# A change to a kernel

A Trainium2 kernel in raw Bass. Each change is traced through the code before it is run; then its result is given, and at the end why.

## The inputs

From the reference program:

~~~python
kernel_name = 'mk_xattn_ffn_d1_seqx_r4_3f722a'
~~~

The reference program's inputs, by name, type and shape:

~~~text
x: float32 [4, 512, 256]
ctx_1024: float32 [4, 512, 256]
L0_xattn_igate_kernel: float32 [768, 8]
L0_xattn_igate_bias: float32 [8]
L0_xattn_fgate_kernel: float32 [768, 8]
L0_xattn_fgate_bias: float32 [8]
L0_ffn_w_router: float32 [256, 32]
L0_ffn_w_gate: float32 [32, 256, 256]
L0_ffn_w_up: float32 [32, 256, 256]
L0_ffn_w_down: float32 [32, 256, 256]
~~~

## The kernel

This version passes the check below. Parts that the changes do not touch are left out, as marked.

~~~python
from contextlib import ExitStack
import concourse.bass as bass
from concourse import mybir
ALU = mybir.AluOpType
ACT = mybir.ActivationFunctionType
F32 = mybir.dt.float32
BF16 = mybir.dt.bfloat16
I32 = mybir.dt.int32
U32 = mybir.dt.uint32
AX_X = mybir.AxisListType.X
P = 128
NEG = -1.0e30
LN_EPS = 1e-5
NORM_EPS = 1e-6
def build(nc, x, ctx_in, ik, ib, fk, fb, w_router, w_gate, w_up, w_down, consts, out):
    B, S, D = x.shape
    NH = ik.shape[1]
    HD = D // NH
    H1 = HD + 1
    CH = S // P
    NT = B * CH
    G = D // P
    HG = P // HD
    E = w_gate.shape[0]
    T = B * S
    C = -(-5 * T // (4 * E))
    SLOTS = E * C
    ROW = D + 4
# ... lines 29 to 36 stand in the diff
    out_rows = out.rearrange("b s d -> (b s) d")
    out_t = out.rearrange("b (c p) d -> p (b c) d", p=P)
    with ExitStack() as stack:
        def sb(name, shape, dt=F32):
            return stack.enter_context(nc.sbuf_tensor(name, shape, dt))
        def psum(name, shape, dt=F32):
# ... lines 43 to 45 left out
        W = sb("W", [P, NSLOT, 3, G, D])
        Wflat = W[:].rearrange("p s m g d -> p s (m g d)")
        rowsX = sb("rowsX", [P, NT, ROW])
        ctxN = sb("ctxN", [P, NT, D])
# ... lines 50 to 52 left out
        xn = sb("xn", [P, 2, D])
        st1 = sb("st1", [P, NT, 6])
        mv1 = sb("mv1", [P, NT, 2])
        ve = sb("ve", [P, 4, NH * H1 + CW - H1])
        vp = sb("vp", [P, 2, NH, H1])
        carried = sb("carried", [P, NH, H1])
        hs = sb("hs", [P, 4, NH, H1])
        sq = sb("sq", [P, 2, NH, HD])
        qm = sb("qm", [P, 2, G, HG, P])
        xt = sb("xt", [P, 2, D])
        xtT = sb("xtT", [P, 2, G, P])
        base = sb("base", [P, 2, D])
# ... lines 65 to 67 left out
        chdec = sb("chdec", [P, B * G, 2])
        small = sb("small", [P, 6, 2, NH])
        st2 = sb("st2", [P, 2, 6])
        bcoef = sb("bcoef", [P, 2, 2, 2])
        gsb = sb("gsb", [P, CH * 2 * B * NH])
        logits = sb("logits", [P, CH, E])
        lwork = sb("lwork", [P, 4, CH, E])
        hot = sb("hot", [P, B, CH, E], BF16)
        hotsum = sb("hotsum", [P, E], BF16)
        hotpart = sb("hotpart", [P, E], BF16)
        rsm = sb("rsm", [P, 8, CH])
        slot = sb("slot", [P, NT], U32)
        wg_in = sb("wg_in", [P, 3 * G, 2, NH])
        wg = sb("wg", [P, 2 * G, CW])
        wr = sb("wr", [P, G, CW])
        bias = sb("bias", [2 * B * NH, 1])
# ... lines 84 to 87 left out
        ident = cst[:, 0:P]
# ... lines 89 to 91 left out
        bgmask = cst[:, o:o + B * G]; o += B * G
        rev = cst[:, o:o + E]; o += E
        tri_f = cst[:, o:o + 2 * P]; o += 2 * P
        neghalf = cst[:, o:o + 2 * NH]; o += 2 * NH
        assert o == NC
        tri, ones = cstb[:, 0:P], cstb[:, P:2 * P]
        R = B * NH
# ... lines 99 to 111 left out
        ext = cut(2 * D).rearrange("p (e r) -> p e r", e=2)
        ebase = cut(4 * D).rearrange("p (e r) -> p e r", e=4)
        eout = cut(4 * D).rearrange("p (e r) -> p e r", e=4)
        extT = cut(2 * G * CW).rearrange("p (e g c) -> p e g c", e=2, g=G)
        esil = cut(2 * G * C).rearrange("p (e g c) -> p e g c", e=2, g=G)
        ehT = cut(2 * G * C).rearrange("p (e g c) -> p e g c", e=2, g=G)
        pq = psum("pq", [P, 4, 512])
        pown = psum("pown", [P, 512])
        pearly = psum("pearly", [P, 512])
        pstate = psum("pstate", [P, 512])
        pmisc = psum("pmisc", [P, 512])
# ... lines 123 to 130 stand in the diff
        cst_in, par_in, par_in2 = sem("cst_in"), sem("par_in"), sem("par_in2")
        w_in = [sem(f"w_in{s}") for s in range(NSLOT)]
        init_set, init_out = sem("init_set"), sem("init_out")
        cstb_set, ones_set = sem("cstb_set"), sem("ones_set")
        ln1_ready, xn_ready, tr1_ready, qk_copied = sem("ln1_ready"), sem("xn_ready"), sem("tr1_ready"), sem("qk_copied")
        rstd1_ready = sem("rstd1_ready")
# ... lines 137 to 141 left out
        m_ready, m_in = sem("m_ready"), [sem(f"m_in{b}") for b in range(B)]
        tokT_done, tok_ready, chsel_ready, chdec_done, chdec_ready = (
            sem("tokT_done"), sem("tok_ready"), sem("chsel_ready"), sem("chdec_done"), sem("chdec_ready"))
        mb_raw, mb_ready = sem("mb_raw"), sem("mb_ready")
        ve_ready, vp_ready = sem("ve_ready"), sem("vp_ready")
        scores_done, exp_done, c_ready = sem("scores_done"), sem("exp_done"), sem("c_ready")
        own_done, early_done, state_done, state_ready = (
            sem("own_done"), sem("early_done"), sem("state_done"), sem("state_ready"))
        fresh_ready, carried_ready, hs_ready = sem("fresh_ready"), sem("carried_ready"), sem("hs_ready")
        sq_ready, z_ready, r_ready = sem("sq_ready"), sem("z_ready"), sem("r_ready")
        norm_step, var_ready, rstd_ready, xt_ready = (
            sem("norm_step"), sem("var_ready"), sem("rstd_ready"), sem("xt_ready"))
        base_ready = sem("base_ready")
        base_out = [sem(f"base_out{i}") for i in range(2)]
        xtT_done, xtT_ready, log_done, log_ready = sem("xtT_done"), sem("xtT_ready"), sem("log_done"), sem("log_ready")
        route_step, lexp_in, lexp_ready, hot_ready, cnt_done, slot_ready = (
            sem("route_step"), sem("lexp_in"), sem("lexp_ready"), sem("hot_ready"), sem("cnt_done"), sem("slot_ready"))
        cnt_read = sem("cnt_read")
        rows_out = sem("rows_out")
# ... lines 161 to 164 left out
        idset, e_pad = sem("idset"), sem("e_pad")
        zeros_set, wg_ready = sem("zeros_set"), sem("wg_ready")
        qm_in = [sem(f"qm_in{i}") for i in range(2)]
        coef_ready = sem("coef_ready")
# ... lines 169 to 174 left out
        def _(sp):
            for b in range(B):
                sp.dma_start(rowsX[:, b * CH:(b + 1) * CH, 0:D], x_t[:, b * CH:(b + 1) * CH, :]).then_inc(x_in[b], 16)
# ... lines 178 to 180 left out
                if b == 0:
                    with nc.allow_non_contiguous_dma(reason="small parameters"):
                        for i, kern in enumerate((ik, fk)):
                            sp.dma_start(wg_in[:, :, i, :], kern.rearrange("(a p) h -> p a h", p=P)).then_inc(par_in, 16)
            with nc.allow_non_contiguous_dma(reason="small parameters"):
                sp.wait_ge(zeros_set, 1)
                sp.dma_start(wr[:, :, 0:E], w_router.rearrange("(g p) e -> p g e", p=P)).then_inc(par_in2, 16)
                for i, bb in enumerate((ib, fb)):
                    for r in range(B):
                        lo = (i * B + r) * NH
                        sp.dma_start(bias[lo:lo + NH, :], bb.rearrange("(h a) -> h a", a=1)).then_inc(par_in2, 16)
            sp.wait_ge(init_set, 2)
            k = SLOTS // P
            sp.dma_start(xbuf.rearrange("(p k) r -> p k r", k=k),
                         xinit[:].unsqueeze(1).broadcast_to([P, k, ROW])).then_inc(init_out, 16)
# ... lines 196 to 201 left out
            def store_base(n):
                sp.wait_ge(base_ready, n + 1)
                sp.dma_start(out_t[:, n, :], base[:, n % 2, :]).then_inc(base_out[n % 2], 16)
            def spread_queries(n):
# ... lines 206 to 210 left out
                for h in range(HG):
                    r = slice(h * HD, (h + 1) * HD)
# ... lines 213 to 216 left out
            for b in range(B):
# ... lines 218 to 229 left out
            def load_rows(q):
                sp.dma_start(erow[0:C, 4 * q % NR:4 * q % NR + 4, :],
                             xbuf[4 * q * C:4 * (q + 1) * C, :].rearrange("(e c) r -> c e r", c=C)
                             ).then_inc(erow_in[q % 4], 16)
            sp.wait_ge(rows_out, 16 * NT)
            for q in range(NR // 4):
                load_rows(q)
            for e in range(E):
                if e % 4 == 3 and e // 4 + NR // 4 < E // 4:
# ... lines 239 to 241 left out
                if e + NSLOT < E:
                    sp.wait_ge(e_y, e + 1)
                    load_expert(e + NSLOT)
            for i in range(4):
                sp.wait_ge(e_stored[i], 16 * (E // 4))
        @block.gpsimd
        def _(pool):
            nc.gpsimd.memset(xinit[:], 0.0).then_inc(init_set, 1)
            pool.wait_ge(init_set, 1)
            nc.gpsimd.iota(xinit[:, D + 3:D + 4].bitcast(I32), pattern=[[0, 1]], base=T,
                           channel_multiplier=0).then_inc(init_set, 1)
            nc.gpsimd.iota(rowsX[:, :, D + 3].bitcast(I32), pattern=[[P, NT]], base=0,
                           channel_multiplier=1).then_inc(idset, 1)
            nc.gpsimd.memset(wr[:], 0.0).then_inc(zeros_set, 1)
# ... lines 256 to 259 left out
            for b in range(B):
                pool.wait_ge(ln1_ready, b + 1)
                v = mv1[:, b * CH:(b + 1) * CH, 1]
                nc.gpsimd.tensor_tensor(v, v, neghalf[:, 0:CH], ALU.pow).then_inc(rstd1_ready, 1)
            def broadcast_m(n, s):
                b, c = divmod(n, CH)
                pool.wait_ge(m_in[b], 16)
                if n >= 4:
# ... lines 268 to 274 stand in the diff
                nc.gpsimd.partition_broadcast(v, m_seq[32 * b:32 * b + 1, :, c, :], channels=P).then_inc(mb_raw, 1)
                pool.wait_ge(mb_raw, n + 1)
                nc.gpsimd.affine_select(out=v, in_=v, compare_op=ALU.is_ge, fill=NEG, base=0,
                                        pattern=[[0, NH], [1, P]], channel_multiplier=-1).then_inc(mb_ready, 1)
            def values(n):
                b, c = divmod(n, CH)
# ... lines 281 to 284 left out
                nc.gpsimd.tensor_tensor(vp[:, n_state(n) % 2],
                                        ve[:, n % 4, 0:NH * H1].rearrange("p (h d) -> p h d", h=NH), w,
                                        ALU.mult).then_inc(vp_ready, 1)
            pool.wait_ge(ones_set, 2)
            pool.wait_ge(zeros_set, 2)
# ... lines 290 to 322 stand in the diff
                if e < E:
                    pool.wait_ge(e_xt, e + 1)
                    if e >= 4:
                        pool.wait_ge(e_out, e - 3)
                    nc.gpsimd.tensor_tensor(ebase[0:C, e % 4, :], erow[0:C, e % NR, 0:D], ext[0:C, e % 2, :],
                                            ALU.add).then_inc(e_base, 1)
                d = e - 2
                if d >= 0:
                    pool.wait_ge(e_out, d + 1)
                    nc.gpsimd.indirect_dma_start(
                        out=out_rows, out_offset=bass.IndirectOffsetOnAxis(
                            ap=erow[0:C, d % NR, D + 3:D + 4].bitcast(U32), axis=0),
                        in_=eout[0:C, d % 4, :], in_offset=None, bounds_check=T - 1,
                        oob_is_err=False).then_inc(e_stored[d % 4], 16)
        @block.scalar
        def _(act):
            for n in range(NT):
                act.wait_ge(tr1_ready, n + 1)
                nc.scalar.copy(qkT[:, :, chunk(n)],
                               pq[:, n % 4, :].rearrange("p (a t) -> p a t", t=P)).then_inc(qk_copied, 1)
# ... lines 343 to 345 left out
            nc.scalar.activation(logf[0:R, :], logf[0:R, :], ACT.Exp, scale=-1.0).then_inc(act_gate, 1)
            act.wait_ge(act_gate, 2)
            nc.scalar.activation(logf[0:R, :], logf[0:R, :], ACT.Ln, bias=1.0).then_inc(softplus_ready, 1)
            act.wait_ge(args_ready, 1)
            nc.scalar.activation(args[0:3 * R, :], args[0:3 * R, :], ACT.Exp).then_inc(exps_ready, 1)
            act.wait_ge(tokT_done, 1)
            nc.scalar.copy(tok[:], pstate[:].rearrange("p (c r) -> p c r", c=CH)).then_inc(tok_ready, 1)
            act.wait_ge(tok_ready, 1)
            def values(n):
# ... lines 355 to 359 left out
                nc.scalar.copy(ve[:, n % 4, 0:NH * H1].rearrange("p (h d) -> p h d", h=NH)[:, :, 0:HD],
                               ctxN[:, n, :].rearrange("p (h d) -> p h d", h=NH)).then_inc(ve_ready, 1)
            act.wait_ge(ones_set, 1)
            def decay_of(n):
                b, c = divmod(n, CH)
                act.wait_ge(mb_ready, n + 1)
                for h in range(NH):
                    v = decay[:, n % 4, h * P:(h + 1) * P]
# ... lines 368 to 410 stand in the diff
                    act.wait_ge(e_h, e - 1)
                nc.scalar.activation(esil[:, e % 2],
                                     pq[:, e % 2, 0:G * CW].rearrange("p (g c) -> p g c", g=G)[:, :, 0:C],
                                     ACT.Silu).then_inc(e_sil, 1)
        @block.tensor
        def _(pe):
            def gates(n):
                pe.wait_ge(qk_copied, n + 1)
                for i in range(2 * G):
                    last = nc.tensor.matmul(pown[:, n * 2 * NH:n * 2 * NH + CW], qkT[:, i, chunk(n)], wg[:, i, :],
                                            start=(i == 0), stop=(i == 2 * G - 1))
                last.then_inc(gates_done, 1)
            pe.wait_ge(cst_in, 16)
            for n in range(NT):
# ... lines 425 to 429 left out
                for i in range(2 * G):
                    src = xn[:, n % 2, i * P:(i + 1) * P] if i < G else ctxN[:, n, (i - G) * P:(i - G + 1) * P]
                    last = nc.tensor.transpose(pq[:, n % 4, i * P:(i + 1) * P], src, ident)
                last.then_inc(tr1_ready, 1)
# ... lines 434 to 439 left out
            for c in range(CH):
                last = nc.tensor.transpose(pearly[0:2 * R, chunk(c)], gsb[:, c * 2 * R:(c + 1) * 2 * R], ident)
            last.then_inc(gatesT_done, 1)
            pe.wait_ge(exps_ready, 1)
            pe.wait_ge(args_ready, 2)
            for c in range(CH):
                last = nc.tensor.transpose(pstate[:, chunk(c)], args[:, chunk(c)], ident)
            last.then_inc(tokT_done, 1)
            pe.wait_ge(chsel_ready, 1)
            nc.tensor.matmul(pmisc[:, 0:2 * B * G], headrow[R:2 * R, :], gsb[R:2 * R, 0:2 * B * G],
                             start=True, stop=True).then_inc(chdec_done, 1)
            def scores(n):
                pe.wait_ge(qm_in[n % 2], 16 * HG * (n // 2 + 1))
                if n >= 2:
                    pe.wait_ge(c_ready, n - 1)
                for g in range(G):
                    last = nc.tensor.matmul(pq[:, 2 * (n % 2) + g, :], kT[:, g, chunk(n)],
                                            qm[:, n % 2, g].rearrange("p h i -> p (h i)"), start=True, stop=True)
                last.then_inc(scores_done, 1)
            def outputs(n):
                c = n % CH
                if c > 0:
                    pe.wait_ge(state_ready, n_state(n - 1))
                    if n_state(n - 1) > 1:
                        pe.wait_ge(carried_ready, n_state(n - 1) - 1)
                    for g in range(G):
                        w = HG * H1
                        last = nc.tensor.matmul(early[:, g * w:(g + 1) * w], qT[:, g, chunk(n)],
                                                state[:, n_state(n - 1) % 2, g, :], start=True, stop=True)
                    last.then_inc(early_done, 1)
                pe.wait_ge(c_ready, n + 1)
                pe.wait_ge(ve_ready, n + 1)
                if n == 0:
                    pe.wait_ge(gates_copied, 1)
                else:
                    pe.wait_ge(hs_ready, n)
                for h in range(NH):
                    last = nc.tensor.matmul(pown[:, h * H1:h * H1 + CW], decay[:, n % 4, h * P:(h + 1) * P],
                                            ve[:, n % 4, h * H1:h * H1 + CW], start=True, stop=True)
                last.then_inc(own_done, 1)
            def state_sum(n):
# ... lines 481 to 484 left out
                else:
                    pe.wait_ge(tok_ready, 1)
                w = HG * H1
                for g in range(G):
                    last = nc.tensor.matmul(pstate[:, g * w:(g + 1) * w], ctxN[:, n, g * P:(g + 1) * P],
# ... lines 490 to 535 stand in the diff
                    pe.wait_ge(e_xtT, e - 1)
                bank = (pown, pearly)[e % 2]
                v = ext[0:C, e % 2, :].rearrange("c (p g) -> c g p", g=G)
                for g in range(G):
                    last = nc.tensor.transpose(bank[:, g * C:(g + 1) * C], v[:, g, :], ident[0:C, 0:C])
                last.then_inc(e_xtT_done, 1)
            def e_gate_up(e):
# ... lines 543 to 548 left out
                for m in range(2):
                    for j in range(G):
                        o_ = pq[:, e % 2, (m * G + j) * CW:(m * G + j + 1) * CW]
                        for g in range(G):
                            w = W[:, s, m, g, :].rearrange("p (m j) -> p j m", j=G)[:, j, :]
                            last = nc.tensor.matmul(o_, w, extT[:, e % 2, g, :], start=(g == 0), stop=(g == G - 1))
                last.then_inc(e_gu, 1)
            def e_down(e):
# ... lines 557 to 559 left out
                for j in range(G):
                    last = nc.tensor.matmul(pq[0:C, 2 + e % 2, 0:D], ehT[:, e % 2, j, :], W[:, e % NSLOT, 2, j, :],
                                            start=(j == 0), stop=(j == G - 1))
                last.then_inc(e_y, 1)
            e_transpose(0)
            for e in range(E):
                if e + 1 < E:
# ... lines 567 to 570 left out
            e_down(E - 1)
        @block.vector
        def _(dve):
            V = nc.vector
            V.memset(wg[:], 0.0).then_inc(wg_ready, 1)
            V.memset(hotsum[:], 0.0).then_inc(cstb_set, 1)
            def xn_of(b):
                dve.wait_ge(rstd1_ready, b + 1)
                for n in range(b * CH, (b + 1) * CH):
                    if n >= 2:
                        dve.wait_ge(tr1_ready, n - 1)
                    V.tensor_scalar(xn[:, n % 2, :], rowsX[:, n, 0:D], mv1[:, n, 0:1], mv1[:, n, 1:2],
                                    ALU.subtract, ALU.mult).then_inc(xn_ready, 1)
            for b in range(B):
                dve.wait_ge(x_in[b], 16)
                for n in range(b * CH, (b + 1) * CH):
                    V.bn_stats(st1[:, n, :], rowsX[:, n, 0:D]).then_inc(gate_step, 1)
# ... lines 588 to 605 left out
            xn_of(B - 1)
            gs = [B * (2 * CH + 1)]
# ... lines 608 to 612 left out
            for c in range(CH):
                last = V.tensor_copy(gsb[:, c * 2 * R:(c + 1) * 2 * R].rearrange("p (g b h) -> p g b h", g=2, b=B),
                                     pgate[:, c])
            last.then_inc(gates_copied, 1)
            dve.wait_ge(gatesT_done, 1)
            dve.wait_ge(par_in2, 16 * (1 + 2 * B))
            V.tensor_scalar(gates_sb[0:2 * R, :], pearly[0:2 * R, :], bias[:, 0:1], None,
# ... lines 620 to 641 left out
            sel = gsb[R:2 * R, 0:2 * B * G].rearrange("p (g k) -> p g k", k=2)
            V.tensor_tensor(sel, bgmask[R:2 * R, :].unsqueeze(2).broadcast_to([R, B * G, 2]),
                            A[R:2 * R, 1:3, P - 1:P].rearrange("p a b -> p b a").broadcast_to([R, B * G, 2]),
                            ALU.mult).then_inc(chsel_ready, 1)
            dve.wait_ge(chdec_done, 1)
            V.tensor_copy(chdec[:], pmisc[:, 0:2 * B * G].rearrange("p (g k) -> p g k", k=2)).then_inc(chdec_ready, 1)
            dve.wait_ge(tok_ready, 1)
            dve.wait_ge(chdec_ready, 1)
            def decay_scores(n):
                dve.wait_ge(scores_done, n + 1)
                dve.wait_ge(exp_done, n + 1)
                V.scalar_tensor_tensor(out=decay[:, n % 4, :],
                                       in0=pq[:, 2 * (n % 2):2 * (n % 2) + 2, :].rearrange("p g i -> p (g i)"),
                                       scalar=float(HD) ** -0.5, in1=decay[:, n % 4, :],
                                       op0=ALU.mult, op1=ALU.mult).then_inc(c_ready, 1)
            def combine(n):
                b, c = divmod(n, CH)
                if n >= 4:
                    dve.wait_ge(norm_step, n // 2 - 1)
                ow = own.rearrange("p (h d) -> p h d", h=NH)
                if c > 0:
                    w = tok[:, c, R + b * NH:R + (b + 1) * NH].unsqueeze(2).broadcast_to([P, NH, H1])
                    dve.wait_ge(early_done, n_state(n - 1))
                    V.tensor_tensor(carried[:], early.rearrange("p (h d) -> p h d", h=NH), w,
                                    ALU.mult).then_inc(carried_ready, 1)
                    dve.wait_ge(carried_ready, n_state(n - 1))
                    dve.wait_ge(own_done, n + 1)
                    V.tensor_tensor(hs[:, n % 4], ow, carried[:], ALU.add).then_inc(hs_ready, 1)
                else:
                    dve.wait_ge(own_done, n + 1)
                    V.tensor_copy(hs[:, n % 4], ow).then_inc(hs_ready, 1)
            def normalizer(q):
                b, c = divmod(2 * q, CH)
                dve.wait_ge(hs_ready, 2 * q + 2)
                total = hs[:, 2 * (q % 2):2 * (q % 2) + 2, :, HD]
                n0 = small[:, 0]
                link(V.scalar_tensor_tensor(out=n0, in0=total, scalar=-1.0, in1=total, op0=ALU.mult, op1=ALU.max))
                link(V.tensor_tensor(n0, n0, tok[:, c:c + 2, 2 * R + b * NH:2 * R + (b + 1) * NH], ALU.max))
                link(V.tensor_scalar(n0, n0, NORM_EPS, None, ALU.add))
                link(V.tensor_tensor(n0, n0, n0, ALU.mult))
                dve.wait_ge(sq_ready, q + 1)
                link(V.tensor_reduce(small[:, 1], sq[:], AX_X, ALU.add))
                if q >= 2:
                    dve.wait_ge(r_ready, q - 1)
                V.scalar_tensor_tensor(out=small[:, 2 + q % 2], in0=n0, scalar=1e-6, in1=small[:, 1],
                                       op0=ALU.mult, op1=ALU.add).then_inc(z_ready, 1)
# ... lines 688 to 692 left out
            def update_state(n):
# ... lines 694 to 708 left out
                for g in range(G):
                    last = V.scalar_tensor_tensor(out=state[:, k % 2, g, :], in0=state[:, (k - 1) % 2, g, :],
                                                  scalar=chdec[:, b * G + g, c - 1:c], in1=fresh[:, g * w:(g + 1) * w],
                                                  op0=ALU.mult, op1=ALU.add)
                last.then_inc(state_ready, 1)
            def residual(q):
                dve.wait_ge(r_ready, q + 1)
                r = small[:, 4 + q % 2].rearrange("p c h -> p (c h)").unsqueeze(2).broadcast_to([P, 2 * NH, HD])
                hv = hs[:, 2 * (q % 2):2 * (q % 2) + 2].rearrange("p c h d -> p (c h) d")[:, :, 0:HD]
                V.tensor_tensor(hv, hv, r, ALU.mult).then_inc(norm_step, 1)
                dve.wait_ge(norm_step, q + 1)
                xv = rowsX[:, 2 * q:2 * q + 2, 0:D]
                x3 = xv.rearrange("p c (h d) -> p c h d", h=NH)
                link(V.tensor_tensor(x3, x3, hs[:, 2 * (q % 2):2 * (q % 2) + 2, :, 0:HD], ALU.add))
                V.bn_stats(st2[:, 0, :], xv[:, 0])
                link(V.bn_stats(st2[:, 1, :], xv[:, 1]))
                V.bn_aggr(rowsX[:, 2 * q, D:D + 2], st2[:, 0, :])
                link(V.bn_aggr(rowsX[:, 2 * q + 1, D:D + 2], st2[:, 1, :]))
                v = rowsX[:, 2 * q:2 * q + 2, D + 1]
                V.tensor_scalar(v, v, LN_EPS, None, ALU.add).then_inc(var_ready, 1)
            def norm_x1(q):
                dve.wait_ge(rstd_ready, q + 1)
                if q >= 1:
                    dve.wait_ge(xtT_done, 2 * q)
                for n in (2 * q, 2 * q + 1):
                    V.tensor_scalar(xt[:, n % 2, :], rowsX[:, n, 0:D], rowsX[:, n, D:D + 1],
                                    rowsX[:, n, D + 1:D + 2], ALU.subtract, ALU.mult).then_inc(xt_ready, 1)
                if q >= 2:
                    dve.wait_ge(base_ready, 2 * q - 2)
                mean, rstd = (rowsX[:, 2 * q:2 * q + 2, D + i] for i in range(2))
                V.tensor_scalar(bcoef[:, q % 2, :, 0], rstd, 1.0, None, ALU.add)
                V.scalar_tensor_tensor(out=bcoef[:, q % 2, :, 1], in0=mean, scalar=-1.0, in1=rstd,
                                       op0=ALU.mult, op1=ALU.mult).then_inc(coef_ready, 1)
            def choose(b):
                dve.wait_ge(log_ready, (b + 1) * CH)
                mx, g3, fm = rsm[:, 0, :], rsm[:, 1, :], rsm[:, 2, :]
                def wide(v):
                    return v.unsqueeze(2).broadcast_to([P, CH, E])
                link(V.tensor_reduce(mx, logits[:], AX_X, ALU.max))
                V.tensor_tensor(lwork[:, 0], logits[:], wide(mx), ALU.subtract).then_inc(lexp_in, 1)
                dve.wait_ge(lexp_in, b + 1)
                link(V.scalar_tensor_tensor(out=lwork[:, 2], in0=lwork[:, 0], scalar=0.0,
                                            in1=rev.unsqueeze(1).broadcast_to([P, CH, E]), op0=ALU.is_ge, op1=ALU.mult))
                link(V.tensor_reduce(fm, lwork[:, 2], AX_X, ALU.max))
                link(V.tensor_tensor(hot[:, b], lwork[:, 2], wide(fm), ALU.is_equal))
                V.engine_nop().then_inc(hot_ready, 1)
                dve.wait_ge(lexp_ready, b + 1)
                link(V.tensor_reduce(g3, lwork[:, 1], AX_X, ALU.add))
                link(V.reciprocal(rowsX[:, b * CH:(b + 1) * CH, D + 2], g3))
            def place(b):
                fm, pos, over, sl = (rsm[:, i, :] for i in range(2, 6))
                dve.wait_ge(cnt_done, b + 1)
                V.tensor_tensor(lwork[:, 3], cnt_ps.rearrange("p (t e) -> p t e", t=CH), hot[:, b],
                                ALU.mult).then_inc(cnt_read, 1)
                dve.wait_ge(cnt_read, b + 1)
                link(V.tensor_reduce(pos, lwork[:, 3], AX_X, ALU.add))
                link(V.tensor_scalar(over, pos, float(C), float(2 * SLOTS), ALU.is_ge, ALU.mult))
                link(V.scalar_tensor_tensor(out=sl, in0=fm, scalar=-float(C), in1=pos, op0=ALU.mult, op1=ALU.add))
                link(V.tensor_tensor(sl, sl, over, ALU.add))
                V.tensor_scalar(slot[:, b * CH:(b + 1) * CH], sl, float(E * C), None, ALU.add).then_inc(slot_ready, 1)
                if b + 1 < B:
                    with nc.allow_low_precision(reason="counts up to 16 are exact in bfloat16"):
# ... lines 771 to 793 stand in the diff
                if e >= 2:
                    dve.wait_ge(e_xtT_done, e - 1)
                    dve.wait_ge(e_base, e - 1)
                r = erow[0:C, e % NR, :]
                V.tensor_scalar(ext[0:C, e % 2, :], r[:, 0:D], r[:, D:D + 1], r[:, D + 1:D + 2],
                                ALU.subtract, ALU.mult).then_inc(e_xt, 1)
# ... lines 800 to 805 left out
            def e_mul(e):
# ... lines 807 to 809 left out
                V.tensor_tensor(ehT[:, e % 2],
                                pq[:, e % 2, G * CW:2 * G * CW].rearrange("p (g c) -> p g c", g=G)[:, :, 0:C],
                                esil[:, e % 2], ALU.mult).then_inc(e_h, 1)
            def e_combine(e):
# ... lines 814 to 817 left out
                V.scalar_tensor_tensor(out=eout[0:C, e % 4, :], in0=pq[0:C, 2 + e % 2, 0:D],
                                       scalar=erow[0:C, e % NR, D + 2:D + 3], in1=ebase[0:C, e % 4, :],
                                       op0=ALU.mult, op1=ALU.add).then_inc(e_out, 1)
            dve.wait_ge(own_done, NT)
            V.memset(extT[:, :, :, C:CW], 0.0).then_inc(e_pad, 1)
# ... lines 823 to 825 left out
            for e in range(E):
                if e + 1 < E:
                    e_evac(e + 1)
                if e + 2 < E:
# ... lines 830 to 833 left out
            e_combine(E - 1)
_INS = ['x', 'ctx_1024', 'L0_xattn_igate_kernel', 'L0_xattn_igate_bias', 'L0_xattn_fgate_kernel',
        'L0_xattn_fgate_bias', 'L0_ffn_w_router', 'L0_ffn_w_gate', 'L0_ffn_w_up', 'L0_ffn_w_down']
def shape_constants(B, D, NH, E):
    import numpy as np
    HD = D // NH
    G, HG, H1 = D // P, P // HD, HD + 1
    R = B * NH
    p = np.arange(P)
    ident = np.eye(P)
    head = np.repeat(np.arange(HG), H1)
    blockmask = np.tile((p[:, None] // HD == head[None, :]) * HD ** -0.5, (1, G))
    r = p - R
    headrow = (r[:, None] % HG == p[None, :] // HD) * 1.0
    bgmask = (r[:, None] // HG == np.arange(B * G)[None, :]) * 1.0
    rev = np.tile(E - np.arange(E), (P, 1))
    before = (p[:, None] < p[None, :]) * 1.0
    return np.concatenate([ident, blockmask, headrow, bgmask, rev, before, np.ones((P, P)),
                           np.full((P, 2 * NH), -0.5)], axis=1).astype(np.float32)
def kernel(**inputs):
# ... lines 854 to 859 left out
    for name in _INS:
        a = _np.ascontiguousarray(inputs[name])
        arrays[f"in_{name}_dram"] = a
        args.append(nc.dram_tensor(f"in_{name}_dram", a.shape, _mybir.dt.from_np(a.dtype), kind="ExternalInput").ap())
# ... lines 864 to 866 left out
    args.append(nc.dram_tensor("in_consts_dram", c.shape, _mybir.dt.from_np(c.dtype), kind="ExternalInput").ap())
    args.append(nc.dram_tensor("out_0_dram", (b, s, d), _mybir.dt.float32, kind="ExternalOutput").ap())
# ... lines 869 to 871 left out
~~~

## The check

Each version is built for the chip and then run in the instruction-level simulator with its race detector on. The run must end, and the outputs must be finite and agree with the reference within bounds. A version can fail by a data race, a semaphore race, a deadlock, NaN or inf, wrong values, a read of memory that it has not written, or a refusal by the build. The simulator fills memory that was never written with NaN and refuses most reads of bytes that still belong to an earlier tile. The race detector takes semaphore waits and drains, with what follows from them, as order. Queue order serves between TensorE's matmuls and transposes, except in the row-tile case below; on another engine it does not order a compute instruction's write after an earlier compute instruction's read, whatever the distance. It also counts as data races, when nothing orders them, two engines on one PSUM bank and 32-partition quadrant, reads included; two matmuls from different row tiles of one tiling mode into one bank and quadrant; and two Pool instructions in which different Q7 cores both read or both write the same 16 partitions, the cores being counted from each operand's start partition. A wait on an engine's compute instruction covers its earlier compute instructions. Most reads of SBUF or PSUM bytes last written under another tensor's name are refused, padding included.

## Change 1, to the kernel above

~~~diff
--- before.py
+++ after.py
@@ -29,8 +29,7 @@
     CW = 96
     NSLOT = 11
     LAG = 5
-    ROUTED = LAG + 1
-    STEPS = NT + ROUTED + 1
+    CHOSEN = LAG + CH
     xbuf = nc.dram_tensor("xbuf", [SLOTS, ROW], F32).ap()
     x_t = x.rearrange("b (c p) d -> p (b c) d", p=P)
     ctx_t = ctx_in.rearrange("b (c p) d -> p (b c) d", p=P)
@@ -123,8 +122,10 @@
         pgate = pown[:, 0:NT * 2 * NH].rearrange("p (b c g h) -> p c g b h", b=B, c=CH, g=2)
         own = pown[:, 0:NH * H1]
         early = pearly[:, 0:NH * H1]
-        xtT_ps = pmisc[:, 0:G * P]
-        log_ps = pmisc[:, 256:256 + CW]
+        def xtT_ps(n):
+            return (pmisc if n <= NT - LAG else pq[:, n % 4])[:, 0:G * P]
+        def log_ps(n):
+            return (pmisc if n <= NT - LAG else pq[:, n % 4])[:, G * P:G * P + CW]
         cnt_ps = pmisc[:, 256 + CW:256 + CW + CH * E]
         x_in = [sem(f"x_in{b}") for b in range(B)]
         c_in = [sem(f"c_in{b}") for b in range(B)]
@@ -268,7 +269,7 @@
                     pool.wait_ge(own_done, n - 3)
                 for signal, count in ((mb_ready, n), (vp_ready, n_state(s) if s >= 0 and n > 1 else 0),
                                       (r_ready, (s - 1) // 2), (rstd_ready, (s - 2) // 2),
-                                      (rows_out, 16 * CH * ((s - 1 - ROUTED) // CH))):
+                                      (rows_out, 16 * CH * ((s - 3 - LAG) // CH))):
                     if count > 0:
                         pool.wait_ge(signal, count)
                 v = decay[:, n % 4, :].rearrange("p (h i) -> p h i", i=P)
@@ -290,33 +291,40 @@
             broadcast_m(0, 0)
             broadcast_m(1, 0)
             pool.wait_ge(tok_ready, 1)
-            for s in range(STEPS):
-                if s < NT and s % CH < CH - 1:
+            def scatter_rows(b):
+                pool.wait_ge(slot_ready, b + 1)
+                if b == 0:
+                    pool.wait_ge(init_out, 16)
+                    pool.wait_ge(idset, 1)
+                for n in range(b * CH, (b + 1) * CH):
+                    nc.gpsimd.indirect_dma_start(
+                        out=xbuf, out_offset=bass.IndirectOffsetOnAxis(ap=slot[:, n:n + 1], axis=0),
+                        in_=rowsX[:, n, :], in_offset=None, bounds_check=SLOTS - 1,
+                        oob_is_err=False).then_inc(rows_out, 16)
+            def head_scale(q):
+                pool.wait_ge(z_ready, q + 1)
+                nc.gpsimd.tensor_tensor(small[:, 4 + q % 2].rearrange("p c h -> p (c h)"),
+                                        small[:, 2 + q % 2].rearrange("p c h -> p (c h)"), neghalf,
+                                        ALU.pow).then_inc(r_ready, 1)
+            def row_scale(q):
+                pool.wait_ge(var_ready, q + 1)
+                v = rowsX[:, 2 * q:2 * q + 2, D + 1]
+                nc.gpsimd.tensor_tensor(v, v, neghalf[:, 0:2], ALU.pow).then_inc(rstd_ready, 1)
+            for s in range(NT):
+                if s % CH < CH - 1:
                     values(s)
                 if s + 2 < NT:
                     broadcast_m(s + 2, s)
-                if s >= ROUTED + CH and (s - ROUTED) % CH == 0 and (s - ROUTED) // CH <= B:
-                    b = (s - ROUTED) // CH - 1
-                    pool.wait_ge(slot_ready, b + 1)
-                    if b == 0:
-                        pool.wait_ge(init_out, 16)
-                        pool.wait_ge(idset, 1)
-                    for n in range(b * CH, (b + 1) * CH):
-                        nc.gpsimd.indirect_dma_start(
-                            out=xbuf, out_offset=bass.IndirectOffsetOnAxis(ap=slot[:, n:n + 1], axis=0),
-                            in_=rowsX[:, n, :], in_offset=None, bounds_check=SLOTS - 1,
-                            oob_is_err=False).then_inc(rows_out, 16)
-                if s % 2 == 0 and 2 <= s <= NT:
-                    q = (s - 2) // 2
-                    pool.wait_ge(z_ready, q + 1)
-                    nc.gpsimd.tensor_tensor(small[:, 4 + q % 2].rearrange("p c h -> p (c h)"),
-                                            small[:, 2 + q % 2].rearrange("p c h -> p (c h)"), neghalf,
-                                            ALU.pow).then_inc(r_ready, 1)
-                if s % 2 == 1 and 3 <= s <= NT + 1:
-                    q = (s - 3) // 2
-                    pool.wait_ge(var_ready, q + 1)
-                    v = rowsX[:, 2 * q:2 * q + 2, D + 1]
-                    nc.gpsimd.tensor_tensor(v, v, neghalf[:, 0:2], ALU.pow).then_inc(rstd_ready, 1)
+                if s >= CHOSEN + 2 and (s - CHOSEN - 2) % CH == 0:
+                    scatter_rows((s - CHOSEN - 2) // CH)
+                if s % 2 == 0 and s >= 2:
+                    head_scale((s - 2) // 2)
+                if s % 2 == 1 and s >= 3:
+                    row_scale((s - 3) // 2)
+            head_scale(NT // 2 - 1)
+            row_scale(NT // 2 - 1)
+            scatter_rows(B - 2)
+            scatter_rows(B - 1)
             for i in range(2):
                 pool.wait_ge(base_out[i], 16 * NT // 2)
             for e in range(E + 2):
@@ -368,43 +376,68 @@
                     last = nc.scalar.activation(v, v, ACT.Exp,
                                                 bias=tok[:, c, 3 * R + b * NH + h:3 * R + b * NH + h + 1])
                 last.then_inc(exp_done, 1)
+            def squares(q):
+                act.wait_ge(hs_ready, 2 * q + 2)
+                if q >= 1:
+                    act.wait_ge(z_ready, q)
+                nc.scalar.activation(sq[:], hs[:, 2 * (q % 2):2 * (q % 2) + 2, :, 0:HD], ACT.Square,
+                                     scale=float(HD) ** -0.5).then_inc(sq_ready, 1)
+            def copy_x1(n):
+                act.wait_ge(xtT_done, n + 1)
+                if n >= 2:
+                    act.wait_ge(log_done, n - 1)
+                nc.scalar.copy(xtT[:, n % 2], xtT_ps(n).rearrange("p (g t) -> p g t", g=G)).then_inc(xtT_ready, 1)
+            def base_rows(n):
+                act.wait_ge(coef_ready, n // 2 + 1)
+                if n >= 2:
+                    act.wait_ge(base_out[n % 2], 16 * (n // 2))
+                nc.scalar.activation(base[:, n % 2, :], rowsX[:, n, 0:D], ACT.Identity,
+                                     bias=bcoef[:, n // 2 % 2, n % 2, 1:2],
+                                     scale=bcoef[:, n // 2 % 2, n % 2, 0:1]).then_inc(base_ready, 1)
+            def copy_logits(n):
+                act.wait_ge(log_done, n + 1)
+                if n >= CH and n % CH == 0:
+                    act.wait_ge(hot_ready, n // CH)
+                nc.scalar.copy(logits[:, n % CH, :], log_ps(n)[:, 0:E]).then_inc(log_ready, 1)
+            def exp_logits(b):
+                act.wait_ge(lexp_in, b + 1)
+                nc.scalar.activation(lwork[:, 1], lwork[:, 0], ACT.Exp).then_inc(lexp_ready, 1)
             values(0)
             values(1)
             decay_of(0)
-            for s in range(STEPS):
+            for s in range(NT):
                 if s + 1 < NT:
                     decay_of(s + 1)
                 if s + 2 < NT:
                     values(s + 2)
-                n = s - LAG
-                if 0 <= n < NT:
-                    act.wait_ge(log_done, n + 1)
-                    if n >= CH and n % CH == 0:
-                        act.wait_ge(hot_ready, n // CH)
-                    nc.scalar.copy(logits[:, n % CH, :], log_ps[:, 0:E]).then_inc(log_ready, 1)
-                if s % 2 == 0 and 2 <= s <= NT:
-                    q = (s - 2) // 2
-                    act.wait_ge(hs_ready, 2 * q + 2)
-                    if q >= 1:
-                        act.wait_ge(z_ready, q)
-                    nc.scalar.activation(sq[:], hs[:, 2 * (q % 2):2 * (q % 2) + 2, :, 0:HD], ACT.Square,
-                                         scale=float(HD) ** -0.5).then_inc(sq_ready, 1)
-                n = s - 4
-                if 0 <= n < NT:
-                    act.wait_ge(xtT_done, n + 1)
-                    if n >= 2:
-                        act.wait_ge(log_done, n - 1)
-                    nc.scalar.copy(xtT[:, n % 2], xtT_ps.rearrange("p (g t) -> p g t", g=G)).then_inc(xtT_ready, 1)
-                    act.wait_ge(coef_ready, n // 2 + 1)
-                    if n >= 2:
-                        act.wait_ge(base_out[n % 2], 16 * (n // 2))
-                    nc.scalar.activation(base[:, n % 2, :], rowsX[:, n, 0:D], ACT.Identity,
-                                         bias=bcoef[:, n // 2 % 2, n % 2, 1:2],
-                                         scale=bcoef[:, n // 2 % 2, n % 2, 0:1]).then_inc(base_ready, 1)
-                if s >= LAG and (s - LAG) % CH == CH - 1 and (s - LAG) // CH < B:
-                    b = (s - LAG) // CH
-                    act.wait_ge(lexp_in, b + 1)
-                    nc.scalar.activation(lwork[:, 1], lwork[:, 0], ACT.Exp).then_inc(lexp_ready, 1)
+                if s >= LAG:
+                    copy_x1(s - LAG)
+                    base_rows(s - LAG)
+                if s >= CHOSEN and (s - CHOSEN) % CH == 0:
+                    exp_logits((s - CHOSEN) // CH)
+                if s % 2 == 0 and s >= 2:
+                    squares((s - 2) // 2)
+                if s >= LAG:
+                    copy_logits(s - LAG)
+            n = NT - LAG
+            copy_x1(n)
+            squares(NT // 2 - 1)
+            base_rows(n)
+            copy_logits(n)
+            copy_x1(n + 1)
+            copy_x1(n + 2)
+            exp_logits(B - 2)
+            copy_logits(n + 1)
+            copy_logits(n + 2)
+            base_rows(n + 1)
+            base_rows(n + 2)
+            copy_x1(n + 3)
+            copy_x1(n + 4)
+            copy_logits(n + 3)
+            copy_logits(n + 4)
+            exp_logits(B - 1)
+            base_rows(n + 3)
+            base_rows(n + 4)
             for e in range(E):
                 act.wait_ge(e_gu, e + 1)
                 if e >= 2:
@@ -490,46 +523,64 @@
                                             vp[:, k % 2, g * HG:(g + 1) * HG, :].rearrange("p h d -> p (h d)"),
                                             start=True, stop=True)
                 last.then_inc(state_done, 1)
-            for s in range(STEPS):
-                if s < NT:
-                    scores(s)
-                n = s - LAG
-                if 0 <= n < NT:
-                    pe.wait_ge(xtT_ready, n + 1)
-                    if n == 0:
-                        pe.wait_ge(par_in2, 16 * (1 + 2 * B))
-                    for g in range(G):
-                        last = nc.tensor.matmul(log_ps, xtT[:, n % 2, g, :], wr[:, g, :], start=(g == 0),
-                                                stop=(g == G - 1))
-                    last.then_inc(log_done, 1)
-                if s >= ROUTED + CH - 1 and (s - ROUTED) % CH == CH - 1 and (s - ROUTED) // CH < B:
-                    b = (s - ROUTED) // CH
-                    pe.wait_ge(hot_ready, b + 1)
-                    pe.wait_ge(log_ready, min(NT, s - LAG + 1))
-                    for t in range(CH):
-                        o_ = cnt_ps[:, t * E:(t + 1) * E]
-                        nc.tensor.matmul(o_, ones, hotsum[:], start=True, stop=False)
-                        for u in range(t):
-                            nc.tensor.matmul(o_, ones, hot[:, b, u, :], start=False, stop=False)
-                        last = nc.tensor.matmul(o_, tri, hot[:, b, t, :], start=False, stop=True)
-                    last.then_inc(cnt_done, 1)
-                n = s - 1
-                if 0 <= n < NT:
-                    outputs(n)
-                if s < NT and s % CH < CH - 1:
+            def router(n):
+                pe.wait_ge(xtT_ready, n + 1)
+                if n == 0:
+                    pe.wait_ge(par_in2, 16 * (1 + 2 * B))
+                for g in range(G):
+                    last = nc.tensor.matmul(log_ps(n), xtT[:, n % 2, g, :], wr[:, g, :], start=(g == 0),
+                                            stop=(g == G - 1))
+                last.then_inc(log_done, 1)
+            def counts(b):
+                pe.wait_ge(hot_ready, b + 1)
+                for t in range(CH):
+                    o_ = cnt_ps[:, t * E:(t + 1) * E]
+                    nc.tensor.matmul(o_, ones, hotsum[:], start=True, stop=False)
+                    for u in range(t):
+                        nc.tensor.matmul(o_, ones, hot[:, b, u, :], start=False, stop=False)
+                    last = nc.tensor.matmul(o_, tri, hot[:, b, t, :], start=False, stop=True)
+                last.then_inc(cnt_done, 1)
+            def transpose_x1(n):
+                pe.wait_ge(xt_ready, n + 1)
+                if n == 0:
+                    pe.wait_ge(chdec_ready, 1)
+                for g in range(G):
+                    last = nc.tensor.transpose(xtT_ps(n)[:, g * P:(g + 1) * P], xt[:, n % 2, g * P:(g + 1) * P], ident)
+                last.then_inc(xtT_done, 1)
+            for s in range(NT):
+                scores(s)
+                if s >= LAG:
+                    if s > LAG:
+                        pe.wait_ge(log_ready, s - LAG)
+                    if s > CHOSEN:
+                        pe.wait_ge(cnt_read, (s - CHOSEN - 1) // CH + 1)
+                    transpose_x1(s - LAG)
+                if s >= 1:
+                    outputs(s - 1)
+                if s % CH < CH - 1:
                     state_sum(s)
-                n = s - 4
-                if 0 <= n < NT:
-                    pe.wait_ge(xt_ready, n + 1)
-                    if n >= 1:
-                        pe.wait_ge(log_ready, n)
-                    else:
-                        pe.wait_ge(chdec_ready, 1)
-                    if s >= ROUTED + CH - 1:
-                        pe.wait_ge(cnt_read, (s - ROUTED + 1) // CH)
-                    for g in range(G):
-                        last = nc.tensor.transpose(xtT_ps[:, g * P:(g + 1) * P], xt[:, n % 2, g * P:(g + 1) * P], ident)
-                    last.then_inc(xtT_done, 1)
+                if s >= CHOSEN and (s - CHOSEN) % CH == 0:
+                    counts((s - CHOSEN) // CH)
+                if s >= LAG:
+                    router(s - LAG)
+            n = NT - LAG
+            pe.wait_ge(log_ready, n)
+            transpose_x1(n)
+            outputs(NT - 1)
+            router(n)
+            pe.wait_ge(c_ready, NT)
+            transpose_x1(n + 1)
+            transpose_x1(n + 2)
+            pe.wait_ge(log_ready, n + 1)
+            counts(B - 2)
+            router(n + 1)
+            router(n + 2)
+            transpose_x1(n + 3)
+            transpose_x1(n + 4)
+            router(n + 3)
+            router(n + 4)
+            pe.wait_ge(cnt_read, B - 1)
+            counts(B - 1)
             def e_transpose(e):
                 pe.wait_ge(e_xt, e + 1)
                 if e >= 2:
@@ -771,23 +822,31 @@
                         link(V.tensor_reduce(hotpart[:], hot[:, b].rearrange("p t e -> p e t"), AX_X, ALU.add))
                     link(V.tensor_tensor(hotsum[:], hotsum[:], hotpart[:], ALU.add))
             dve.wait_ge(cstb_set, 2)
-            for s in range(STEPS):
-                if s < NT:
-                    decay_scores(s)
-                if s < NT and s % CH < CH - 1:
+            for s in range(NT):
+                if s > CHOSEN and (s - CHOSEN - 1) % CH == 0:
+                    place((s - CHOSEN - 1) // CH)
+                decay_scores(s)
+                if s >= CHOSEN and (s - CHOSEN) % CH == 0:
+                    choose((s - CHOSEN) // CH)
+                if s % CH < CH - 1:
                     update_state(s)
-                if 0 <= s - 1 < NT:
+                if s >= 1:
                     combine(s - 1)
-                if s % 2 == 0 and 4 <= s <= NT + 2:
+                if s % 2 == 0 and s >= 2:
+                    normalizer((s - 2) // 2)
+                if s % 2 == 0 and s >= 4:
                     norm_x1((s - 4) // 2)
-                if s % 2 == 0 and 2 <= s <= NT:
-                    normalizer((s - 2) // 2)
-                if s % 2 == 1 and 3 <= s <= NT + 1:
+                if s % 2 == 1 and s >= 3:
                     residual((s - 3) // 2)
-                if s >= ROUTED + CH - 1 and (s - ROUTED) % CH == CH - 1 and (s - ROUTED) // CH < B:
-                    place((s - ROUTED) // CH)
-                if s >= LAG + CH - 1 and (s - LAG) % CH == CH - 1 and (s - LAG) // CH < B:
-                    choose((s - LAG) // CH)
+            combine(NT - 1)
+            normalizer(NT // 2 - 1)
+            norm_x1(NT // 2 - 2)
+            choose(B - 2)
+            place(B - 2)
+            residual(NT // 2 - 1)
+            norm_x1(NT // 2 - 1)
+            choose(B - 1)
+            place(B - 1)
             def e_norm(e):
                 if e % 4 == 0:
                     dve.wait_ge(erow_in[e // 4 % 4], 16 * (e // NR + 1))
~~~

### Trace

**Step 1. Inventory, in diff order.**
- Constants: `ROUTED` and `STEPS` go, and `CHOSEN = LAG + CH` arrives.
- `xtT_ps` and `log_ps` become functions of n: bank `pmisc` for `n <= NT - LAG`, else `pq[:, n % 4]`. `cnt_ps` stays in `pmisc`.
- `broadcast_m`: the `rows_out` count changes.
- Pool: scatter, head scale and row scale become functions; a loop of NT trips plus a tail.
- Scalar: `squares`, `copy_x1`, `base_rows`, `copy_logits`, `exp_logits`; `copy_x1` and `base_rows` move from lag 4 to lag 5; a tail.
- Tensor: `router`, `counts`, `transpose_x1`. The router matmuls move to the end of a trip, after `counts`. The waits on `log_ready` and `cnt_read` move.
- Vector: `place` moves to the head of a trip, `choose` follows `decay_scores`, and there is a tail.

**Step 2. Sizes.** `early` spans `NH*H1`. `pmisc` holds `G*P` columns and then the logits at column 256 formerly, so G = 2 and D = 256. `pq[:, 2*(n%2)+g, :]` takes HG*P = 512 columns, so HG = 4, HD = 32, NH = 8. `pstate` viewed with `c=CH` gives CH = 4. The remark "counts up to 16" fits NT = 16 and so B = 4; `m_seq[32 * b...]` agrees. C ≤ 96 and the `cnt_ps` width in a 512-column bank fit E = 32, C = 80. Then CHOSEN = 9 and NT - LAG = 11. `log_ps` at 256:352 and `cnt_ps` at 352:480 share the single `pmisc` bank with `xtT_ps` at 0:256. Chunks 12 to 15 use `pq` banks 0 to 3.

**Step 3. `rows_out` count in `broadcast_m`.** At s = 12 the count is 64*((12-8)//4) = 64. `scatter_rows(0)` is issued by Pool at s = 11, since 11 = CHOSEN + 2. The wait is met by an earlier instruction of the same queue, and `init_out` and `slot_ready` do not depend on it. At s = 8 to 11 the count is 0. No self-block here.

**Step 4. Can the steady loop stall at s = 9?** Vector's `choose(0)` waits `log_ready` 4, from `copy_logits(3)` at Scalar's s = 8, after `router(3)` at PE's s = 8. It then waits `lexp_ready` 1, which is Scalar's s = 9, behind `copy_x1(4)` and `base_rows(4)`. `copy_x1(4)` needs `xtT_done` 5, from PE's `transpose_x1(4)` at s = 9, which needs `xt_ready` 5 from `norm_x1(2)` at Vector's s = 8. That one needs `rstd_ready` 3, from Pool's s = 7. Every edge goes back, so the trip proceeds.

**Step 5. `pmisc` at PE's s = 9, before the counts.** The issue order is `scores(9)`, wait `log_ready` 4, `transpose_x1(4)` into `pmisc` 0:256, `outputs(8)`, `state_sum(9)`, `counts(0)` into `pmisc` 352:480, `router(4)` into `pmisc` 256:352. Scalar reads the transposes by `copy_x1(4)`: `act.wait_ge(xtT_done, n + 1)` and then `nc.scalar.copy(xtT[:, n % 2], xtT_ps(n)...)`.

Question: is `counts(0)` held until that copy has ended? Its only wait is `pe.wait_ge(hot_ready, b + 1)`; the former `log_ready` wait is gone. `hot_ready` 1 is raised in `choose(0)` by `V.engine_nop().then_inc(hot_ready, 1)`, ahead of `dve.wait_ge(lexp_ready, b + 1)`. So it needs `log_ready` 4 and Vector's `decay_scores(9)`, hence `exp_done` 10. Scalar raises that in `decay_of(9)` at its s = 8, before `copy_x1(4)`. `outputs(8)` waits `c_ready` 9, `ve_ready` 9 and `hs_ready` 8, all earlier. Some waits of `state_sum` are left out; the printed lines contain nothing that brings `xtT_ready` 5 to PE before `counts(0)`. Only `router(4)` waits for it, one call later. The PE write and Scalar's read thus meet in one bank over all four quadrants, with nothing printed to order them.

**Step 6. `pmisc` after the counts.** Vector's `place(0)` at s = 10 does `dve.wait_ge(cnt_done, b + 1)` and reads `cnt_ps`. `cnt_done` rises on the last `counts(0)` matmul. PE then goes straight into `router(4)`, whose waits are `xtT_ready` 5 and nothing on `cnt_read`. The wait `pe.wait_ge(cnt_read, (s - CHOSEN - 1) // CH + 1)` comes at s = 10, ahead of `transpose_x1(5)`, after `router(4)` has already been issued.

In the other direction: does `place(0)` wait for `router(4)`? Vector's waits before it are `choose(0)` (`lexp_ready` 1, which implies `copy_x1(4)`, not the router), `update_state(9)`, `combine(8)` (`own_done` 9, issued before the counts) and `residual(3)` (`r_ready` 4). None waits on `log_done` 5 or `log_ready` 5. `router` and `counts` are printed whole, so PE has no hidden wait between them. The router's write of `pmisc` and Vector's read of `pmisc` are unordered; the columns are disjoint, but the Trainium skill's PSUM page says a different address in the same bank and quadrant still collides.

**Step 7. A third pair, same place.** Scalar's `copy_logits(4)` reads `pmisc` after `log_done` 5, while `place(0)` reads it after `cnt_done` 1. Two readers on different engines count too, and no wait orders them. All of this repeats for b = 1 at s = 13 and 14, with `router(8)`.

**Step 8. Tail, PE.** `transpose_x1(11)` follows `log_ready` 11. `c_ready` 16 frees the `pq` banks before chunks 12 and 13 write banks 0 and 1. `counts(2)` follows `log_ready` 12, so Scalar has finished with `pmisc`, and later routers use `pq`. `counts(3)` follows `cnt_read` 3. The tail is guarded; the loop lacks the same guard.

**Step 9. Tail, liveness.** `norm_x1(6)` needs `xtT_done` 12, from `transpose_x1(11)`. `exp_logits(2)` stands behind `copy_x1(13)`, which needs `xt_ready` 14 from `norm_x1(6)`, ahead of `choose(2)`. `copy_x1(14)` needs `log_done` 13 from `router(12)`, whose `xtT_ready` 13 is already issued. `place(2)` needs `counts(2)`, held by `log_ready` 12 and `hot_ready` 3, both reachable. Pool's tail follows `z_ready` 8 and `var_ready` 8. No cycle shows.

**Step 10. Operands.** `pq[:, n % 4]` slices are legal PSUM operands for PE writes and Scalar reads, and 352 columns fit a bank. `router` starts each group with `start=(g == 0)` after the transposes are copied out. Values look unchanged.

**Step 11. Weighing.** The loop has unordered accesses to `pmisc` at s = 9: `counts(0)` against `copy_x1(4)`, and more firmly `router(4)` against `place(0)`, where both sides are fully printed. The expected outcome is a data race on a PSUM bank, met well before the tail. Deadlock and wrong values rank far behind.

Verdict before the run: it fails with a data race (chance of passing: 6 in 100).

### Result

The version failed with a data race.

~~~text
PsumBankConflict: PSUM bank conflict (core 0): PE WRITE(pmisc) and the earlier Activation READ(pmisc) both use PSUM bank 7, partitions 0-31, and nothing orders them: the earlier instruction is Activation instruction #138 and engine PE is only synchronized with Activation instructions through #128.
Prior Instruction I-1081 : ACT TensorCopy wait:S[log_done]>=3 out=[dt.float32@xtT_set:[[512, 128], [1, 256]]] in=[dt.float32@pmisc_set:[[512, 128], [1, 256]]]  update:S[xtT_ready]++1
Current Instruction I-1769 :  PE Matmult wait:S[hot_ready]>=1 out=[dt.float32@pmisc_set+352:[[512, 128], [1, 32]]] in=[dt.bfloat16@hotsum_set:[[32, 128], [1, 32]], dt.bfloat16@cstb_set+128:[[256, 128], [1, 128]]] start_tensor_calc=True stop_tensor_calc=False tile_size=(128, 128) tile_position=(0, 0) 
~~~

## Trying a fix

Step 5 found this: the PE write at `pmisc` column 352 behind `hot_ready` 1 is `counts(0)`, and the Activation read with its `log_done` 3 wait is `copy_x1(4)`. Steps 6 and 7 name the next pairs, against `place(0)`. The repair orders both sides of the loop's counts.

~~~diff
--- before.py
+++ after.py
@@ -561,5 +561,7 @@
                     state_sum(s)
                 if s >= CHOSEN and (s - CHOSEN) % CH == 0:
+                    pe.wait_ge(xtT_ready, s - LAG + 1)
                     counts((s - CHOSEN) // CH)
+                    pe.wait_ge(cnt_read, (s - CHOSEN) // CH + 1)
                 if s >= LAG:
                     router(s - LAG)
~~~

At s = 9 `xtT_ready` 5 ends the read in `copy_x1(4)` before the counts; `cnt_read` 1 holds `router(4)`, and so `copy_logits(4)`, until `place(0)` has read the bank. The new risk is a deadlock, but `place(0)` needs only `cnt_done` 1 and Vector's trip 9, whose printed waits do not need `router(4)`. The same holds at s = 13, and the tail is already guarded. Left-out waits and a hidden second fault remain the lesser risk. Chance of passing: 85 in 100.

The patched version passed the check.

The run confirms that the three `pmisc` pairs are ordered and that the loop still ends in the simulator; the patched version was not run on a chip. The patch cures the fault. It gives up the overlap of `router(4)` with Vector's work up to the read in `place(0)`, and leaves the `cnt_read` wait before `transpose_x1(5)` redundant. No run tested either added wait alone.

## Why change 1 failed

The rule is in the message and on the Trainium skill's PSUM page: two engines on one bank and quadrant collide, disjoint columns included. Before the change the router ran ahead of the counts, `pe.wait_ge(log_ready, min(NT, s - LAG + 1))` kept them behind Scalar's reads, and the same trip's `cnt_read` wait held PE's next write to `pmisc`. That page measures `PSUM_COLLISION` with wrong reads, so a chip is exposed when the accesses overlap in time (not run).

The trace in hindsight. Step 5 decided it: it named the reported pair and the lost `log_ready` wait. It left open the unseen waits of `state_sum`; the message settles that they did not order the pair. Step 2 inferred its shapes; the message's 256 and 32 columns and offset 352 agree with G*P, E and the `cnt_ps` start.

The faults of steps 6 and 7, `place(0)` against `router(4)` and `copy_logits(4)`, were not reported in any run. Nothing in the printed code of the failing version orders them, though part of `update_state`, which Vector runs before `place(0)`, is left out, so steps 6, 7 and 11 claim slightly more than the print shows. The patched version orders both by its `cnt_read` wait. Its pass bears out the trace's findings of no deadlock and a guarded tail, in the simulator.

To carry over. When matmul groups that share a PSUM bank are reordered, recheck for each neighbouring pair which wait keeps every other engine off that bank, at any column, in the quadrants that the groups touch, and whether a removed wait on one column range was also guarding another.
